# Cross attention widened from 77 to 128 key rows in the score and value products, with zeroed padding in the value stack

A Trainium2 kernel in raw Bass, reviewed for correctness before it was run.

## The reference

~~~python
import numpy as np
import jax
import jax.numpy as jnp
def _softmax(x, axis=-1):
    return jax.nn.softmax(x, axis=axis)
def _gelu(x):
    return jax.nn.gelu(x, approximate=True)
def _silu(x):
    return jax.nn.silu(x)
def _sigmoid(x):
    return jax.nn.sigmoid(x)
def _layernorm(x, axis=-1, eps=1e-05):
    m = jnp.mean(x, axis=axis, keepdims=True)
    v = jnp.var(x, axis=axis, keepdims=True)
    return (x - m) / jnp.sqrt(v + eps)
def _scatter_add(tgt, idx, src, axis=0):
    return tgt.at[idx].add(src)
def _segment_sum(src, seg, n):
    return jax.ops.segment_sum(src, seg, n)
kernel_name = 'mk_xattn_seq_d1_seqx_r4_59fe81'
def setup_inputs(seed: int=0):
    np.random.seed(seed)
    _w = jnp.asarray
    def _rec_inputs():
        import jax
        import jax.numpy as jnp
        _rk = jax.random.key(seed)
        x = -0.0002928 + 1 * jax.random.normal(jax.random.fold_in(_rk, 1), (2, 1024, 256), jnp.float32)
        _lenS = 1024 - jax.random.randint(jax.random.fold_in(_rk, 7), (2,), 0, max(1, 1024 // 4) + 1, jnp.int32)
        _lenS2 = 77 - jax.random.randint(jax.random.fold_in(_rk, 8), (2,), 0, max(1, 77 // 4) + 1, jnp.int32)
        _ctx_1024P = jax.random.normal(jax.random.fold_in(_rk, 11), (2, 16, 256), jnp.float32)
        _ctx_1024c = jax.random.dirichlet(jax.random.fold_in(_rk, 511), 0.3 * jnp.ones((16,), jnp.float32), (2, 77))
        _ctx_1024t = jnp.einsum('bsk,bkd->bsd', _ctx_1024c, _ctx_1024P)
        _ctx_1024t = _ctx_1024t * jax.lax.rsqrt(jnp.mean(jnp.square(_ctx_1024t)) + 1e-12) * 0.953939
        ctx_1024 = -1.39393e-06 + 0.999914 * (_ctx_1024t + 0.3 * jax.random.normal(jax.random.fold_in(_rk, 611), (2, 77, 256), jnp.float32))
        return (x, ctx_1024)
    x, ctx_1024 = _rec_inputs()
    def _L0_xattn_setup():
        import jax, jax.numpy as jnp
        import numpy as np
        B, T, TE, C, H = (2, 512, 512, 256, 16)
        DH = C // H
        EPS = 1e-05
        def _ln(x, g, b):
            mu = jnp.mean(x, axis=-1, keepdims=True)
            var = jnp.mean((x - mu) ** 2, axis=-1, keepdims=True)
            return (x - mu) * jax.lax.rsqrt(var + EPS) * g + b
        def _mha(xn, kv_src, Wq, bq, Wk, bk, Wv, bv, causal):
            q = jnp.einsum('btc,hcd->bhtd', xn, Wq) + bq[None, :, None, :]
            k = jnp.einsum('bsc,hcd->bhsd', kv_src, Wk) + bk[None, :, None, :]
            v = jnp.einsum('bsc,hcd->bhsd', kv_src, Wv) + bv[None, :, None, :]
            scale = DH ** (-0.5)
            scores = jnp.einsum('bhtd,bhsd->bhts', q, k) / scale
            if causal:
                Tq, Ts = (scores.shape[-2], scores.shape[-1])
                mask = jnp.tril(jnp.ones((Tq, Ts), dtype=bool))
                scores = jnp.where(mask[None, None], scores, -jnp.inf)
            attn = jax.nn.softmax(scores, axis=-1)
            out = jnp.einsum('bhts,bhsd->bhtd', attn, v)
            b_, h_, t_, d_ = out.shape
            return out.transpose(0, 2, 1, 3).reshape(b_, t_, h_ * d_)
        key = jax.random.key(seed)
        ks = jax.random.split(key, 24)
        s = 0.02
        d = {'x': jax.random.normal(ks[0], (B, T, C), jnp.float32), 'encoder_out': jax.random.normal(ks[1], (B, TE, C), jnp.float32), 'Wq_s': jax.random.normal(ks[2], (H, C, DH)) * s, 'bq_s': jnp.zeros((H, DH)), 'Wk_s': jax.random.normal(ks[3], (H, C, DH)) * s, 'bk_s': jnp.zeros((H, DH)), 'Wv_s': jax.random.normal(ks[4], (H, C, DH)) * s, 'bv_s': jnp.zeros((H, DH)), 'W1': jax.random.normal(ks[5], (C, C)) * s, 'b1': jnp.zeros((C,)), 'g1': jnp.ones((C,)), 'be1': jnp.zeros((C,)), 'Wq_c': jax.random.normal(ks[6], (H, C, DH)) * s, 'bq_c': jnp.zeros((H, DH)), 'Wk_c': jax.random.normal(ks[7], (H, C, DH)) * s, 'bk_c': jnp.zeros((H, DH)), 'Wv_c': jax.random.normal(ks[8], (H, C, DH)) * s, 'bv_c': jnp.zeros((H, DH)), 'W2': jax.random.normal(ks[9], (C, C)) * s, 'b2': jnp.zeros((C,)), 'g2': jnp.ones((C,)), 'be2': jnp.zeros((C,)), 'g3': jnp.ones((C,)), 'be3': jnp.zeros((C,)), 'Wf1': jax.random.normal(ks[10], (C, 4 * C)) * s, 'bf1': jnp.zeros((4 * C,)), 'Wf2': jax.random.normal(ks[11], (4 * C, C)) * s, 'bf2': jnp.zeros((C,))}
        return d
    _L0_xattn_all = _L0_xattn_setup()
    _L0_xattn_in = {k: v for k, v in _L0_xattn_all.items() if k in ('Wq_s', 'bq_s', 'Wk_s', 'bk_s', 'Wv_s', 'bv_s', 'W1', 'b1', 'g1', 'be1', 'Wq_c', 'bq_c', 'Wk_c', 'bk_c', 'Wv_c', 'bv_c', 'W2', 'b2', 'g2', 'be2', 'g3', 'be3', 'Wf1', 'bf1', 'Wf2', 'bf2')}
    del _L0_xattn_all
    return {'x': x, 'ctx_1024': ctx_1024, 'L0_xattn_Wq_s': _L0_xattn_in['Wq_s'], 'L0_xattn_bq_s': _L0_xattn_in['bq_s'], 'L0_xattn_Wk_s': _L0_xattn_in['Wk_s'], 'L0_xattn_bk_s': _L0_xattn_in['bk_s'], 'L0_xattn_Wv_s': _L0_xattn_in['Wv_s'], 'L0_xattn_bv_s': _L0_xattn_in['bv_s'], 'L0_xattn_W1': _L0_xattn_in['W1'], 'L0_xattn_b1': _L0_xattn_in['b1'], 'L0_xattn_g1': _L0_xattn_in['g1'], 'L0_xattn_be1': _L0_xattn_in['be1'], 'L0_xattn_Wq_c': _L0_xattn_in['Wq_c'], 'L0_xattn_bq_c': _L0_xattn_in['bq_c'], 'L0_xattn_Wk_c': _L0_xattn_in['Wk_c'], 'L0_xattn_bk_c': _L0_xattn_in['bk_c'], 'L0_xattn_Wv_c': _L0_xattn_in['Wv_c'], 'L0_xattn_bv_c': _L0_xattn_in['bv_c'], 'L0_xattn_W2': _L0_xattn_in['W2'], 'L0_xattn_b2': _L0_xattn_in['b2'], 'L0_xattn_g2': _L0_xattn_in['g2'], 'L0_xattn_be2': _L0_xattn_in['be2'], 'L0_xattn_g3': _L0_xattn_in['g3'], 'L0_xattn_be3': _L0_xattn_in['be3'], 'L0_xattn_Wf1': _L0_xattn_in['Wf1'], 'L0_xattn_bf1': _L0_xattn_in['bf1'], 'L0_xattn_Wf2': _L0_xattn_in['Wf2'], 'L0_xattn_bf2': _L0_xattn_in['bf2']}
def reference(x, ctx_1024, L0_xattn_Wq_s, L0_xattn_bq_s, L0_xattn_Wk_s, L0_xattn_bk_s, L0_xattn_Wv_s, L0_xattn_bv_s, L0_xattn_W1, L0_xattn_b1, L0_xattn_g1, L0_xattn_be1, L0_xattn_Wq_c, L0_xattn_bq_c, L0_xattn_Wk_c, L0_xattn_bk_c, L0_xattn_Wv_c, L0_xattn_bv_c, L0_xattn_W2, L0_xattn_b2, L0_xattn_g2, L0_xattn_be2, L0_xattn_g3, L0_xattn_be3, L0_xattn_Wf1, L0_xattn_bf1, L0_xattn_Wf2, L0_xattn_bf2):
    import jax
    import jax.numpy as jnp
    def _L0_xattn_ref(x, encoder_out, Wq_s, bq_s, Wk_s, bk_s, Wv_s, bv_s, W1, b1, g1, be1, Wq_c, bq_c, Wk_c, bk_c, Wv_c, bv_c, W2, b2, g2, be2, g3, be3, Wf1, bf1, Wf2, bf2):
        import jax, jax.numpy as jnp
        import numpy as np
        B, T, TE, C, H = (2, 512, 512, 256, 16)
        DH = C // H
        EPS = 1e-05
        def _ln(x, g, b):
            mu = jnp.mean(x, axis=-1, keepdims=True)
            var = jnp.mean((x - mu) ** 2, axis=-1, keepdims=True)
            return (x - mu) * jax.lax.rsqrt(var + EPS) * g + b
        def _mha(xn, kv_src, Wq, bq, Wk, bk, Wv, bv, causal):
            q = jnp.einsum('btc,hcd->bhtd', xn, Wq) + bq[None, :, None, :]
            k = jnp.einsum('bsc,hcd->bhsd', kv_src, Wk) + bk[None, :, None, :]
            v = jnp.einsum('bsc,hcd->bhsd', kv_src, Wv) + bv[None, :, None, :]
            scale = DH ** (-0.5)
            scores = jnp.einsum('bhtd,bhsd->bhts', q, k) / scale
            if causal:
                Tq, Ts = (scores.shape[-2], scores.shape[-1])
                mask = jnp.tril(jnp.ones((Tq, Ts), dtype=bool))
                scores = jnp.where(mask[None, None], scores, -jnp.inf)
            attn = jax.nn.softmax(scores, axis=-1)
            out = jnp.einsum('bhts,bhsd->bhtd', attn, v)
            b_, h_, t_, d_ = out.shape
            return out.transpose(0, 2, 1, 3).reshape(b_, t_, h_ * d_)
        xn1 = _ln(x, g1, be1)
        sa = _mha(xn1, xn1, Wq_s, bq_s, Wk_s, bk_s, Wv_s, bv_s, causal=True)
        x = x + (sa @ W1 + b1)
        xn2 = _ln(x, g2, be2)
        ca = _mha(xn2, encoder_out, Wq_c, bq_c, Wk_c, bk_c, Wv_c, bv_c, causal=False)
        x = x + (ca @ W2 + b2)
        xn3 = _ln(x, g3, be3)
        ff = jax.nn.relu(xn3 @ Wf1 + bf1) @ Wf2 + bf2
        return x + ff
    x = _L0_xattn_ref(x, ctx_1024, L0_xattn_Wq_s, L0_xattn_bq_s, L0_xattn_Wk_s, L0_xattn_bk_s, L0_xattn_Wv_s, L0_xattn_bv_s, L0_xattn_W1, L0_xattn_b1, L0_xattn_g1, L0_xattn_be1, L0_xattn_Wq_c, L0_xattn_bq_c, L0_xattn_Wk_c, L0_xattn_bk_c, L0_xattn_Wv_c, L0_xattn_bv_c, L0_xattn_W2, L0_xattn_b2, L0_xattn_g2, L0_xattn_be2, L0_xattn_g3, L0_xattn_be3, L0_xattn_Wf1, L0_xattn_bf1, L0_xattn_Wf2, L0_xattn_bf2)
    return x
_drawn_inputs = setup_inputs
def setup_inputs(seed=0):
    import zlib
    import numpy as np
    out = dict(_drawn_inputs(seed))
    spreads = {'L0_xattn_bq_s': (0.0, 0.8),
     'L0_xattn_bk_s': (0.0, 0.8),
     'L0_xattn_bv_s': (0.0, 0.1),
     'L0_xattn_b1': (0.0, 0.1),
     'L0_xattn_g1': (1.0, 0.6),
     'L0_xattn_be1': (0.0, 0.743),
     'L0_xattn_bq_c': (0.0, 0.41),
     'L0_xattn_bk_c': (0.0, 0.8),
     'L0_xattn_bv_c': (0.0, 0.273),
     'L0_xattn_b2': (0.0, 0.1),
     'L0_xattn_g2': (1.0, 0.6),
     'L0_xattn_be2': (0.0, 0.8),
     'L0_xattn_g3': (1.0, 0.555),
     'L0_xattn_be3': (0.0, 0.571),
     'L0_xattn_bf1': (0.0, 0.1),
     'L0_xattn_bf2': (0.0, 0.1)}
    factors = {}
    for name, (base, spread) in spreads.items():
        noise = np.random.default_rng([zlib.crc32(name.encode()), seed]).standard_normal(out[name].shape)
        drawn = base * np.exp(spread * noise) if base else spread * noise
        out[name] = jnp.asarray(drawn.astype(out[name].dtype))
    for name, factor in factors.items():
        out[name] = (out[name] * factor).astype(out[name].dtype)
    return out
~~~

## The kernel before

This version passed the check below.

Parts that the change does not touch are left out, as marked.

~~~python
from contextlib import ExitStack
import concourse.bass as bass
from concourse import mybir
ALU = mybir.AluOpType
ACT = mybir.ActivationFunctionType
AX = mybir.AxisListType
F32 = mybir.dt.float32
F32R = mybir.dt.float32r
BF16 = mybir.dt.bfloat16
P = 128
B, T, C, H, D = 2, 1024, 256, 16, 16
S_CTX = 77
FF = 4 * C
EPS = 1e-5
HI, LO = 0, 1
PASSES = [(HI, HI), (HI, LO), (LO, HI)]
KC = C // P
CHUNK = 512
CT = CHUNK // P
NCH = B * T // CHUNK
TILES = T // P
GH = 4
NG = B * H // GH
GW = GH * D
PARTS = 3
QP = [0, 0, 0, 1, 1, 2]
KP = [0, 1, 2, 0, 1, 0]
ROWS = D * len(QP)
ROWS_S = ROWS + PARTS
SCALE = float(D) ** 0.5
NEG = -1e30
BANK = 512
M_BANKS = 3
S_BANKS = 3
P_SLOTS = 3
BQ_S, BK_S, BQ_C, BK_C, G1, BE1, G2, BE2, G3, BE3, BF1 = 0, 2, 4, 6, 8, 10, 12, 14, 16, 18, 20
NCOLS = 20 + FF // P
BV_S, B1, BV_C, B2, BF2 = range(5)
W1, WQ_C, W2 = 0, C, 2 * C
class Attention:
    def __init__(self, causal, keys, buffers, lead, gap, rows):
        self.causal, self.keys, self.nb = causal, keys, buffers
        self.kt = -(-keys // P)
# ... lines 44 to 106 left out
    def unit_width(self, u):
        ui, _, k = self.units[u]
        return min(BANK, self.steps[ui][1] - k * BANK)
    def unit_index(self, g, ui):
        return g * len(self.units) + sum(u[0] < ui for u in self.units)
    def behind(self, what, g, u):
        lag, unit = self.moves[what]
        return g - lag if g >= lag and u == unit else None
    def left(self, what):
        return range(NG - self.moves[what][0], NG)
# ... lines 117 to 123 left out
SELF = Attention(True, T, buffers=3, lead=1.35, gap=0.12, rows=[(6.8, 6.9, 7.15), (7.3, 7.4, 7.6)])
CROSS = Attention(False, S_CTX, buffers=5, lead=2.3, gap=0.5, rows=[(7.05, 7.15, 7.55), (7.6, 7.7, 7.99)])
ACT_NORMS = [0, 1, 2, 3, 2 * NCH, 2 * NCH + 1]
SELF_EARLY = [14, 18, 22, 26, 30, 36, 44]
CROSS_EARLY = [12, 16]
# ... lines 129 to 131 left out
def build(nc, x, w_qkv, w_ctx, w_mid, w_f1, w_f2, ctx_t, cols, rows, out):
    x_d = x.rearrange("b t c -> (b t) c").rearrange("(n p) c -> p n c", p=P)
    out_d = out.rearrange("b t c -> (b t) c").rearrange("(n p) c -> p n c", p=P)
    q_dram = nc.dram_tensor("q_parts", (PARTS, NG, GW, T), BF16).ap()
    k_dram = nc.dram_tensor("k_parts", (PARTS, NG, GW, T), BF16).ap()
    qc_dram = nc.dram_tensor("qc_parts", (PARTS, NG, GW, T), BF16).ap()
    recip_dram = nc.dram_tensor("recip_rows", (2, NG // 2, 2 * GH, T), F32).ap()
    kc_dram = nc.dram_tensor("kc_parts", (PARTS, NG, GW, S_CTX), BF16).ap()
    with ExitStack() as ctx:
        def sb(name, shape, dt=F32):
            return ctx.enter_context(nc.sbuf_tensor(name, shape, dt))
        def sem(name):
            return ctx.enter_context(nc.semaphore(name))
# ... lines 145 to 151 left out
        neghalf = sb("neghalf", [P, CT])
        arena_h = sb("arena_h", [P, NG // 2 * T])
        heads_out = arena_h[:, :].rearrange("p (g t) -> p g t", g=NG // 2)
        recips = sb("recips", [P, T])
        sums = sb("sums", [P, 2 * GH * T // P])
        n_qkv, n_ctx = KC * 3 * C, KC * 2 * C
        wqkv = arena_h[:, 0:n_qkv].rearrange("p (k n) -> p k n", k=KC)
        wctx = arena_h[:, n_qkv:n_qkv + n_ctx].rearrange("p (k n) -> p k n", k=KC)
        ctxt = arena_h[:, n_qkv + n_ctx:n_qkv + n_ctx + KC * B * S_CTX].rearrange("p (k n) -> p k n", k=KC)
        with ExitStack() as self_only:
            arena_v = self_only.enter_context(nc.sbuf_tensor("arena_v", [P, NG * TILES * GW], F32))
        wf1_low = sb("wf1_low", [P, KC, FF], F32R)
        sb("wf2_place", [P, FF // P, C])
        v_self = arena_v[:, :].rearrange("p (g i c) -> p g i c", g=NG, i=TILES)
        wf1 = arena_v[:, 0:KC * FF].rearrange("p (k n) -> p k n", k=KC)
        wf2 = arena_v[:, KC * FF:2 * KC * FF].rearrange("p (k n) -> p k n", k=FF // P)
        v_ctx = sb("v_ctx", [S_CTX, NG, GW])
        wf1_high = sb("wf1_high", [P, KC, FF], F32R)
        wf1r = (wf1_high[:, :, :], wf1_low[:, :, :])
        v_group = sb("v_group", [P, 3, TILES, GH, 32])
        out_t = sb("out_t", [P, T])
        max_a = sb("max_a", [P, 2, GH, TILES])
        max_b = sb("max_b", [P, 2, GH, 4])
        neg_m = sb("neg_m", [P, GH * TILES])
        neg_r = sb("neg_r", [P, GH * TILES])
        shift = sb("shift", [P, PARTS, GH * TILES], BF16)
        shift_t = sb("shift_t", [PARTS * GH * TILES, P], BF16)
        parts = sb("parts", [P, 4, PARTS, CHUNK], BF16)
        stats = sb("stats", [P, CT, 6])
        mean_var = sb("mean_var", [P, 2, CT, 2])
        veps = sb("veps", [P, 2, CT])
        rstd = sb("rstd", [P, 2, CT])
        neg_mean = sb("neg_mean", [P, 2, CT])
        xn = sb("xn", [P, 2, CT, C])
        with ExitStack() as attention_only:
            stacks = attention_only.enter_context(nc.sbuf_tensor("stacks", [ROWS_S, 6, GH, T], BF16))
            arena_p = attention_only.enter_context(nc.sbuf_tensor("arena_p", [P, P_SLOTS * GH * T], F32))
        q_stack = stacks[:, 0:5, :, :]
        k_self = stacks[:, 3:6, :, :]
        k_ctx = stacks[:, 5, :, :].rearrange("p h t -> p (h t)")[:, 0:NG * GH * S_CTX]\
            .rearrange("p (g h t) -> p g h t", g=NG, h=GH)
        probs = arena_p[:, :].rearrange("p (s h t) -> p s h t", s=P_SLOTS, h=GH)
        wf2r = sb("wf2r", [P, 2, FF // P, C], F32R)
        hid_r = sb("hid_r", [P, 2, FF // P, CHUNK], F32R)
        xn_r = sb("xn_r", [P, 2, 2, KC, CHUNK], F32R)
        sb("scratch_place", [P, 4 * 1024])
        wqkv_r = sb("wqkv_r", [P, 2, KC, 3 * C], F32R)
        at = [4 * 1024]
        def scratch(*shape):
            n = 1
            for s in shape:
                n *= s
            a = arena_p[:, at[0]:at[0] + n]
            at[0] += n
            names = "abcd"[:len(shape)]
            if len(shape) == 1:
                return a
            return a.rearrange("p (" + " ".join(names) + ") -> p " + " ".join(names),
                               **{k: s for k, s in zip(names, shape)})
        xn_t = scratch(2, KC, CHUNK)
        rest = scratch(4, CHUNK)
        full = rest[:, 0:2, :]
        ps = ctx.enter_context(nc.psum_tensor("ps", [P, 8, 512], F32))
        acc = ps[:, 6:8, :].rearrange("p b (j c) -> p (b j) c", c=C)
        out_region = ps[:, 6:8, :].rearrange("p b n -> p (b n)")
        def m_bank(use):
            return ps[:, S_BANKS + use % M_BANKS, :]
        x_in = [sem(f"x_in{n}") for n in range(NCH)]
        wqkv_in, col_in, row_in, ctx_in, mid_in, ff_in = (sem(n) for n in
            ("wqkv_in", "col_in", "row_in", "ctx_in", "mid_in", "ff_in"))
        consts = sem("consts")
        ln_stats, ln_var, ln_veps, ln_rstd, ln_done = (sem(n) for n in
            ("ln_stats", "ln_var", "ln_veps", "ln_rstd", "ln_done"))
        ln_neg, ln_pow = sem("ln_neg"), sem("ln_pow")
        bias_added = sem("bias_added")
        tp_full, tp_read = sem("tp_full"), sem("tp_read")
        ring_full = sem("ring_full")
        acc_full, acc_read = sem("acc_full"), sem("acc_read")
        split_a, split_v, split_b, split_p = (sem(n) for n in ("split_a", "split_v", "split_b", "split_p"))
        half_in = sem("half_in")
        parts_out = [sem(f"parts_out{s}") for s in range(4)]
# ... lines 233 to 237 left out
        class Sems:
            def __init__(self, pre, a):
# ... lines 240 to 242 left out
                self.shift_in = [s(f"shift_in{p}") for p in range(a.nb)]
                self.v_set = s("v_set")
                self.max_full, self.max_read = s("max_full"), s("max_read")
                self.maxima = s("maxima")
# ... lines 247 to 262 left out
        U_KC, U_QC, U_H = 4 * NCH, 4 * NCH + 2, 4 * NCH + 2 + 2 * NCH
        def split_unit(u):
            if u < U_KC:
                n, s = divmod(u, 4)
                dst, c0 = (k_dram, BK_S) if s % 2 else (q_dram, BQ_S)
                hh = s // 2
            elif u < U_QC:
                hh = u - U_KC
                d = [kc_dram[:, 4 * b + 2 * hh:4 * b + 2 * hh + 2, :, :] for b in range(B)]
                return B * S_CTX, BK_C + hh, [(a.rearrange("p g r t -> (g r) p t"), b * S_CTX, S_CTX)
                                              for b, a in enumerate(d)]
            else:
                n, hh = divmod(u - U_QC, 2)
                dst, c0 = qc_dram, BQ_C
            b, t0 = n // 2, (n % 2) * CHUNK
            a = dst[:, 4 * b + 2 * hh:4 * b + 2 * hh + 2, :, t0:t0 + CHUNK]
            return CHUNK, c0 + hh, [(a.rearrange("p g r t -> (g r) p t"), 0, CHUNK)]
        def parts_landed(u):
            return 16 * sum(2 if U_KC <= v < U_QC else 1 for v in range(u % 4, u + 1, 4))
        def unit_bank(u):
            if u < U_KC:
# ... lines 284 to 291 left out
        def pack_heads(eng, s, g):
            eng.wait_ge(s.out_copied, g + 1)
            r0 = GW * (g % 2)
            for h in range(GH):
                eng.dma_start(heads_out[r0 + h * D:r0 + (h + 1) * D, g // 2, :],
                              out_t[2 * D * h:2 * D * h + D, :]).then_inc(s.heads_in, 16)
        block = ctx.enter_context(nc.Block())
        @block.sync
        def _(sp):
# ... lines 301 to 311 left out
            def store_parts(u):
                width, _, dsts = split_unit(u)
                sp.wait_ge(split_p, u + 1)
                for dst, c0, w in dsts:
                    sp.dma_start(dst, parts[:, u % 4, :, c0:c0 + w]).then_inc(parts_out[u % 4], 16)
            def load_blocks(src, dst, which, gs, arrived, lo=0, hi=None, blks=range(len(QP))):
                for blk in blks:
                    sp.dma_start(dst[blk * D:(blk + 1) * D, :, lo:hi],
                                 src[which[blk], gs, :, lo:hi].rearrange("g (h d) t -> d (g h) t", d=D))\
                        .then_inc(arrived, 16)
            def load_half(half):
                lo, hi = half * CHUNK, (half + 1) * CHUNK
                arrived = S1.q_in[0] if half else half_in
                for slot in range(2):
                    sp.wait_ge(parts_out[slot], parts_landed(4 * half + slot))
                load_blocks(q_dram, q_stack[:, 0, :, :], QP, slice(0, 1), arrived, lo, hi)
                load_blocks(k_dram, k_self[:, 0, :, :], KP, slice(0, 1), arrived, lo, hi)
            def load_stacks(a, s, g, blks=range(2 * len(QP))):
# ... lines 330 to 334 left out
                if a.causal:
                    load_blocks(k_dram, k_self[:, par, :, :], KP, slice(g, g + 1), s.q_in[par],
                                blks=[b - len(QP) for b in blks if b >= len(QP)])
            def attention(a, s, lo, hi=None):
                def load_shift(g):
                    sp.wait_ge(s.max_read, a.use_at["shift", g] + 1)
# ... lines 341 to 360 left out
                for op, *what in a.pe[lo:hi]:
# ... lines 362 to 370 left out
                    if a.causal and op == "score" and what[0] == NG - 1 and a.step_end(*what) == 1:
                        sp.wait_ge(S1.v_set, NG)
                        sp.dma_start(wf1, w_f1.rearrange("(k p) n -> p k n", p=P)).then_inc(ff_in, 16)
                        sp.dma_start(wf2, w_f2.rearrange("(k p) n -> p k n", p=P)).then_inc(ff_in, 16)
                    if op == "score" and what[0] and what[1] in a.load_at:
# ... lines 376 to 378 left out
                        if a.causal and what[0] == NG - 2 and blk < len(KP):
                            sp.wait_ge(S1.scores, len(a.units) * (NG - 2))
                            load_blocks(kc_dram, k_ctx.rearrange("p g h t -> p (g h) t"), KP, slice(0, NG), S2.k_in,
                                        blks=[blk])
                if hi is None:
                    if not a.causal:
                        pack_sums(sp, s, NG - 2)
# ... lines 386 to 392 left out
            def wait_parts(units):
                for slot in range(4):
                    sp.wait_ge(parts_out[slot], parts_landed(max(u for u in range(units) if u % 4 == slot)))
            for u in range(U_QC):
                if u in (NCH, 2 * NCH):
                    load_half(u // NCH - 1)
# ... lines 399 to 402 left out
            load_stacks(SELF, S1, 2)
            wait_parts(U_QC)
            attention(SELF, S1, 0)
            for n in range(NCH):
                if n == NCH - 1:
                    attention(CROSS, S2, 0, CROSS_EARLY[-1])
                store_parts(U_QC + 2 * n)
                store_parts(U_QC + 2 * n + 1)
                if n == 1:
                    wait_parts(U_QC + NCH)
                if n >= 1 and n < NCH - 1:
                    load_stacks(CROSS, S2, 2 * n - 2)
# ... lines 415 to 425 left out
        def _(pool):
            c = [0]
            def made(ins, n=1):
                ins.then_inc(consts, 1)
                c[0] += 1
            made(pool.memset(identf[:, :], 0.0))
# ... lines 432 to 446 left out
                        .then_inc(ln_neg, 1)
                pool.wait_ge(ln_veps, k + 1)
                pool.tensor_tensor(rstd[:, k % 2, :], veps[:, k % 2, :], neghalf[:, :], ALU.pow)\
                    .then_inc(ln_pow if k in ACT_NORMS else ln_rstd, 1)
                if k in ACT_NORMS:
                    pool.wait_ge(ln_pow, ACT_NORMS.index(k) + 1)
                    pool.wait_ge(ln_neg, ACT_NORMS.index(k) + 1)
                    pool.tensor_tensor(neg_mean[:, k % 2, :], neg_mean[:, k % 2, :], rstd[:, k % 2, :], ALU.mult)\
                        .then_inc(ln_rstd, 1)
            def add_bias(k):
                n = k % NCH
                r = (B1, B2, BF2)[k // NCH]
                pool.wait_ge(ln_done, CT * (k + 1))
                if k == 0:
                    pool.wait_ge(row_in, 16)
                for j in range(CT):
                    xt = xs[:, n * CT + j, :]
                    ins = pool.tensor_tensor(xt, xt, row[:, r, :], ALU.add)
                ins.then_inc(bias_added, 1)
            def third_parts(*units):
                for u in units:
                    width, _, _ = split_unit(u)
                    p = parts[:, u % 4, :, 0:width]
                    pool.wait_ge(split_b, u + 1)
                    pool.tensor_tensor(p[:, 2, :], rest[:, u % 4, 0:width], p[:, 1, :], ALU.subtract)\
                        .then_inc(split_p, 1)
            def weight_halves(high, low, w, done):
                pool.tensor_copy(high, w).then_inc(done, 1)
                pool.wait_ge(done, 1)
                pool.tensor_tensor(low, w, high, ALU.subtract).then_inc(done, 1)
            def attention(a, s, lo=0, hi=None):
                def set_v(g):
                    pool.wait_ge(acc_read, 2 * a_at["v", 1 + 2 * (g // (NG // B))] + 2 if a.causal
                                 else 2 * a_at["vc", 0] + 2)
                    if a.causal:
                        at_least(pool, s.pv, a.n_steps * (g - 2))
                        src = v_self[:, g, :, :].rearrange("p i (h d) -> p i h d", d=D)
                        dst = v_group[:, g % 3, :, :, 0:D]
                    else:
                        src = v_ctx[:, :, :].rearrange("p g (h d) -> p g h d", d=D)
                        dst = v_group[0:S_CTX, 0, :, :, 0:D]
                    pool.tensor_copy(dst, src).then_inc(s.v_set, 1)
                def split_shift(g):
                    pool.wait_ge(s.maxima, g + 1)
                    m = max_a[:, g % 2, :, :].rearrange("p h i -> p (h i)")
                    base = 5 * g
                    pool.tensor_scalar(neg_m[:, :], m, -1.0, None, ALU.mult).then_inc(s.shift_step, 1)
                    pool.wait_ge(s.shift_step, base + 1)
                    pool.tensor_copy(shift[:, 0, :], neg_m[:, :]).then_inc(s.shift_step, 1)
                    pool.wait_ge(s.shift_step, base + 2)
                    pool.tensor_tensor(neg_r[:, :], neg_m[:, :], shift[:, 0, :], ALU.subtract)\
                        .then_inc(s.shift_step, 1)
                    pool.wait_ge(s.shift_step, base + 3)
                    pool.tensor_copy(shift[:, 1, :], neg_r[:, :]).then_inc(s.shift_step, 1)
                    pool.wait_ge(s.shift_step, base + 4)
                    pool.tensor_tensor(shift[:, 2, :], neg_r[:, :], shift[:, 1, :], ALU.subtract)\
                        .then_inc(s.shift_step, 1)
                def mask(g, ui):
                    pool.wait_ge(s.exps, a.unit_index(g, ui + 1))
                    for i, q0, w, off in a.steps[ui][0]:
                        blk = probs[:, a.probs_slot(g, ui), :, off:off + P]
                        pool.affine_select(out=blk, in_=blk, compare_op=ALU.is_ge, fill=0.0, base=0,
                                           pattern=[[0, GH], [1, P]], channel_multiplier=-1).then_inc(s.masked, 1)
                if lo == 0:
                    set_v(0)
                for op, *what in a.pe[lo:hi]:
                    if op == "m" and a.uses[what[0]] == ("chunk", a.uses[what[0]][1], len(a.chunks) - 1):
                        g = a.uses[what[0]][1]
                        split_shift(g)
                        if not a.causal and g in (NG - 5, NG - 4):
                            add_bias(NCH + 2 + g - (NG - 5))
                        if not a.causal and g == NG - 1:
                            pool.wait_ge(ff_in, 32)
                            weight_halves(*wf1r, wf1, wf1_halves)
                    if op == "norm":
                        ln_root((NCH if a.causal else 2 * NCH) + what[0])
                    if op == "score" and a.causal and a.step_end(*what) is not None:
                        mask(what[0], a.step_end(*what))
                        if a.step_end(*what) == 0 and what[0] + 1 < NG:
                            set_v(what[0] + 1)
            made(pool.memset(v_group[:, :, :, :, D:32], 1.0))
            def low_half(k):
                for kc in range(KC):
# ... lines 530 to 547 left out
            pool.wait_ge(bias_added, NCH)
            made(pool.memset(k_self[ROWS:ROWS_S, :, :, :], 1.0))
            pool.wait_ge(consts, 9)
            third_parts(*range(12, U_QC))
            attention(SELF, S1)
            add_bias(NCH)
            add_bias(NCH + 1)
            third_parts(*range(U_QC, U_QC + 4))
            ln_root(NCH + 2)
            ln_root(NCH + 3)
            third_parts(U_QC + 4, U_QC + 5)
            attention(CROSS, S2, 0, CROSS_EARLY[1])
            third_parts(U_QC + 6, U_QC + 7)
            attention(CROSS, S2, CROSS_EARLY[1])
            pool.wait_ge(S2.pv, CROSS.n_steps * NG)
# ... lines 563 to 570 left out
        def _(act):
            def copy_norm(k):
                i, p = k, k % 2
                gcol, bcol = ((G1, BE1), (G2, BE2), (G3, BE3))[k // NCH]
                for kc in range(KC):
# ... lines 576 to 578 left out
                    if kc == 0 and NCH + 2 <= k < 2 * NCH:
                        act.wait_ge(ring_full, U_QC + 2 * (k - NCH - 2) + 2)
                    if kc == 0 and 2 * NCH + 2 <= k:
                        act.wait_ge(ring_full, U_H + 8 * (k - 2 * NCH - 2) + 8)
# ... lines 583 to 585 left out
                    if k >= 2 * NCH or k < NCH:
                        nc.scalar.activation(xn_r[:, HI, p, kc, :], ps[:, kc, :], ACT.Identity,
                                             scale=col[:, gcol + kc:gcol + kc + 1],
                                             bias=col[:, bcol + kc:bcol + kc + 1]).then_inc(xn_full, 1)
                    nc.scalar.activation(xn_t[:, p, kc, :], ps[:, kc, :], ACT.Identity,
                                         scale=col[:, gcol + kc:gcol + kc + 1],
                                         bias=col[:, bcol + kc:bcol + kc + 1]).then_inc(tp_read, 1)
# ... lines 593 to 610 left out
            def attention(a, s):
                def exp(g, u):
                    ui, h, k = a.units[u]
                    unit, width = len(a.units) * g + u, a.unit_width(u)
                    if u == 0 or a.units[u - 1][0] != ui:
                        at_least(act, s.pv, a.n_steps * g + ui - P_SLOTS + 1)
                    act.wait_ge(s.scores, unit + 1)
                    nc.scalar.activation(probs[0:a.kp, a.probs_slot(g, ui), h, k * BANK:k * BANK + width],
                                         ps[0:a.kp, unit % S_BANKS, 0:width], ACT.Exp, scale=SCALE)\
# ... lines 620 to 656 left out
            split(range(4 * (NCH - 1), U_QC))
            act.wait_ge(split_p, U_QC)
            act.wait_ge(acc_full, 2 * a_at["vc", 0] + 2)
            act.wait_ge(tp_full, 2 * NCH)
# ... lines 661 to 663 left out
            for n in range(NCH):
                if n >= 2:
                    copy_norm(NCH + n)
                split(range(U_QC + 2 * n, U_QC + 2 * n + 2))
            act.wait_ge(split_p, U_H)
            act.wait_ge(ring_full, U_H)
            attention(CROSS, S2)
# ... lines 671 to 687 left out
        def _(pe):
            def turn_norm(k):
                i, p = k, k % 2
                pe.wait_ge(ln_done, CT * (k + 1))
                for kc in range(KC):
                    at_least(pe, tp_read, 2 * (i - 1) + kc + 1)
                    for j in range(CT):
                        ins = nc.tensor.transpose(ps[:, kc, j * P:(j + 1) * P], xn[:, p, j, kc * P:(kc + 1) * P],
                                                  identf[:, :])
                    ins.then_inc(tp_full, 1)
            def ring_free(u):
                if u < U_KC:
# ... lines 700 to 709 left out
                elif u < U_H:
                    n, hh = divmod(u - U_QC, 2)
                    if hh and n >= 2:
                        pe.wait_ge(acc_read, 2 * a_at["w", 2 * NCH - 1] + 1)
# ... lines 714 to 717 left out
            def project(u, k, weights, rhs, width, n_terms=KC):
                ring_free(u)
                for t in range(n_terms):
                    ins = nc.tensor.matmul(ps[:, unit_bank(u), 0:width], weights(t), rhs(t),
                                           start=(t == 0), stop=(t == n_terms - 1))
                ins.then_inc(ring_full, 1)
            def rows_product(key, lhs_t, rhs, n_k):
                i = a_at[key]
                for half in range(2):
# ... lines 727 to 729 left out
                    if half == 0 and key == ("w", NCH + 2):
                        pe.wait_ge(split_v, U_QC + 4)
                    for j in (2 * half, 2 * half + 1):
                        for k in range(n_k):
                            ins = nc.tensor.matmul(acc[:, j, :], lhs_t(k, j), rhs(k), start=(k == 0),
                                                   stop=(k == n_k - 1))
                    ins.then_inc(acc_full, 1)
            def qkv(n):
                p = n % 2
# ... lines 739 to 752 left out
            def context():
                pe.wait_ge(ctx_in, 32)
                for hh in range(2):
                    project(U_KC + hh, 0, lambda kc: wctx[:, kc, hh * P:(hh + 1) * P], lambda kc: ctxt[:, kc, :],
                            B * S_CTX)
                i = a_at["vc", 0]
                pe.wait_ge(acc_read, 2 * i)
                pe.wait_ge(split_v, U_QC)
                for b in range(B):
                    for kc in range(KC):
                        ins = nc.tensor.matmul(acc[0:S_CTX, 2 * b, :], ctxt[:, kc, b * S_CTX:(b + 1) * S_CTX],
                                               wctx[:, kc, C:2 * C], start=(kc == 0), stop=(kc == KC - 1))
                    ins.then_inc(acc_full, 1)
            def attention(a, s, lo, hi=None):
                def k_rows(n, g, h, lo, hi):
                    return (k_self[0:n, g % a.nb, h, lo:hi] if a.causal else k_ctx[0:n, g, h, lo:hi])
                def chunk(use, g, c):
                    t, h0, nh, s0, w = a.chunks[c]
                    if c == 0 and g == 0 and a.causal:
                        pe.wait_ge(half_in, 16 * len(QP) * 2)
                    elif c == (a.late_chunk if g == 0 else 0):
                        pe.wait_ge(s.q_in[g % a.nb], 16 * len(QP) * (1 + a.causal) * (g // a.nb + 1))
                        if g == 0 and not a.causal:
                            pe.wait_ge(s.k_in, 16 * len(KP))
                    diagonal = a.causal and s0 + w == (t + 1) * P
                    for h in range(h0, h0 + nh):
                        o = (h - h0) * w
                        ins = nc.tensor.matmul(m_bank(use)[:, o:o + w],
                                               q_stack[0:ROWS, g % a.nb, h, t * P:(t + 1) * P],
                                               k_rows(ROWS, g, h, s0, s0 + w), start=True, stop=not diagonal)
                        if diagonal:
                            ins = nc.tensor.matmul(m_bank(use)[:, o + w - P:o + w], identb[:, :], maskb[:, :],
                                                   start=False, stop=True)
                    return ins
                def shift_rows(use, g):
                    pe.wait_ge(s.shift_step, 5 * (g + 1))
                    dst = m_bank(use).bitcast(BF16)[0:PARTS * GH * TILES, 0:P]
                    return nc.tensor.transpose(dst, shift[:, :, :].rearrange("p a b -> p (a b)"), identb[:, :])
                def rows(use, n, half):
                    pe.wait_ge(s.heads_done, KC)
                    if a.causal and n == 0:
                        pe.wait_ge(mid_in, 16)
                    w0 = W1 if a.causal else W2
                    for j in range(2):
                        t0 = n * CHUNK + (2 * half + j) * P
                        for kc in range(KC):
                            ins = nc.tensor.matmul(m_bank(use)[:, j * C:(j + 1) * C], heads_out[:, kc, t0:t0 + P],
                                                   wmid[:, kc, w0:w0 + C], start=(kc == 0), stop=(kc == KC - 1))
                    return ins
                def score(g, u):
                    ui, h, k = a.units[u]
                    unit = len(a.units) * g + u
                    if u == 0:
                        pe.wait_ge(s.shift_in[g % a.nb], 16 * PARTS * (g // a.nb + 1))
                    at_least(pe, s.exps, unit - S_BANKS + 1)
                    for i, q0, w, off in a.steps[ui][0]:
                        lo, hi = max(off, k * BANK), min(off + w, (k + 1) * BANK)
                        if lo < hi:
                            keys = min(P, a.keys - i * P)
                            ins = nc.tensor.matmul(ps[0:keys, unit % S_BANKS, lo - k * BANK:hi - k * BANK],
                                                   k_rows(ROWS_S, g, h, i * P, i * P + keys),
                                                   q_stack[:, g % a.nb, h, q0 + lo - off:q0 + hi - off],
                                                   start=True, stop=True)
                    ins.then_inc(s.scores, 1)
                def product(g, ui):
                    if a.causal:
                        pe.wait_ge(s.masked, a.masks(g, ui))
                    else:
                        pe.wait_ge(s.exps, a.unit_index(g, ui + 1))
                    if ui == 0:
                        pe.wait_ge(s.v_set, g + 1 if a.causal else 1)
                        at_least(pe, s.out_copied, g)
                    slot = a.probs_slot(g, ui)
                    for i, q0, w, off in a.steps[ui][0]:
                        for bank in range(2):
                            lo, hi = max(q0, BANK * bank), BANK * (bank + 1)
                            if lo >= hi:
                                continue
                            last = i == a.kt - 1 or a.causal and bank == 0 and i == 3
                            for h in range(GH):
                                v = v_group[0:a.kp, g % 3, i, h, :] if a.causal else v_group[0:a.kp, 0, g, h, :]
                                o = off + lo - q0
                                ins = nc.tensor.matmul(out_region[32 * h:32 * h + 32, lo:hi], v,
                                                       probs[0:a.kp, slot, h, o:o + hi - lo],
                                                       start=(i == 0), stop=last, skip_group_check=True)
                    ins.then_inc(s.pv, 1)
                for op, *what in a.pe[lo:hi]:
                    if op == "score":
                        score(*what)
                    elif op == "product":
                        product(*what)
                    elif op == "m":
                        use = what[0]
                        kind, *of = a.uses[use]
                        at_least(pe, s.max_read, use - M_BANKS + 1)
                        {"chunk": chunk, "shift": shift_rows, "rows": rows}[kind](use, *of)\
                            .then_inc(s.max_full, 1)
            pe.wait_ge(consts, 7)
            for k in range(NCH):
                turn_norm(k)
                if k:
                    qkv(k - 1)
            attention(SELF, S1, SELF.late_chunk, SELF_EARLY[0])
            qkv(NCH - 1)
            attention(SELF, S1, SELF_EARLY[4], SELF_EARLY[5])
            context()
            attention(SELF, S1, SELF_EARLY[5], SELF_EARLY[6])
            pe.wait_ge(split_v, U_QC)
            pe.wait_ge(acc_read, 2 * a_at["vc", 0] + 2)
            pe.wait_ge(consts, 9)
            attention(SELF, S1, SELF_EARLY[6])
            pe.wait_ge(S1.max_read, len(SELF.uses))
            pe.wait_ge(S1.exps, NG * len(SELF.units))
            def heads_product(k, s, w0):
                b, t0 = k % NCH // 2, k % 2 * CHUNK
                pe.wait_ge(s.heads_done, KC * (b + 1))
                rows_product(("w", k), lambda kc, j: heads_out[:, KC * b + kc, t0 + j * P:t0 + (j + 1) * P],
                             lambda kc: wmid[:, kc, w0:w0 + C], KC)
            def qc(n):
                k = NCH + n
                pe.wait_ge(tp_read, 2 * k + 2)
                for hh in range(2):
                    project(U_QC + 2 * n + hh, k, lambda kc: wmid[:, kc, WQ_C + hh * P:WQ_C + (hh + 1) * P],
                            lambda kc: xn_t[:, k % 2, kc, :], CHUNK)
            turn_norm(NCH)
# ... lines 878 to 904 left out
            def hidden(n):
                k = 2 * NCH + n
                pe.wait_ge(xn_low, KC * (n + 1))
                for f in range(FF // P):
# ... lines 909 to 911 left out
                    for i, (kc, hw, hx) in enumerate(terms):
                        ins = nc.tensor.matmul(ps[:, 2 + u % 4, :], wf1r[hw][:, kc, f * P:(f + 1) * P],
                                               xn_r[:, hx, k % 2, kc, :], start=(i == 0),
                                               stop=(i == len(terms) - 1))
                    ins.then_inc(ring_full, 1)
            for n in range(NCH):
                hidden(n)
# ... lines 919 to 924 left out
        def _(dve):
            def ln_sums(k):
# ... lines 927 to 932 left out
                for j in range(CT):
                    ins = nc.vector.bn_aggr(mean_var[:, p, j, :], stats[:, j, :])
                ins.then_inc(ln_var, 1)
            def ln_apply(k):
                n, p = k % NCH, k % 2
# ... lines 938 to 950 left out
            def add_v(n):
                b, i0 = n // 2, (n % 2) * CT
                for half in range(2):
                    dve.wait_ge(acc_full, 2 * a_at["v", n] + half + 1)
                    for j in (2 * half, 2 * half + 1):
                        dst = v_self[:, 4 * b:4 * b + 4, i0 + j, :]
                        ins = nc.vector.tensor_tensor(dst, acc[:, j, :].rearrange("p (g c) -> p g c", g=4),
                                                      row[:, BV_S, :].rearrange("p (g c) -> p g c", g=4), ALU.add)
                    ins.then_inc(acc_read, 1)
            def add_half(bank, n, half):
                xt = xs[:, n * CT + 2 * half:n * CT + 2 * half + 2, :]
                return nc.vector.tensor_tensor(xt, bank, xt, ALU.add)
            def add_rows(key, n, bias_k):
# ... lines 964 to 968 left out
                dve.wait_ge(acc_read, 2 * i + 2)
            def attention(a, s, lo, hi=None):
                def chunk(use, g, c):
                    t, h0, nh, s0, w = a.chunks[c]
# ... lines 973 to 1001 left out
                def divide_heads(g):
                    if g % 2 == 0:
                        return
                    dve.wait_ge(s.recips_in, 16 * (g // 2 + 1))
                    dve.wait_ge(s.heads_in, 16 * GH * (g + 1))
                    o = heads_out[:, g // 2, :]
                    nc.vector.tensor_tensor(o, o, recips[:, :], ALU.mult).then_inc(s.heads_done, 1)
# ... lines 1009 to 1100 left out
def kernel(x, ctx_1024, **w):
# ... lines 1102 to 1123 left out
    args = [nc.dram_tensor(f"in_{k}", v.shape, mybir.dt.from_np(v.dtype), kind="ExternalInput").ap()
            for k, v in arrays.items()]
    out = nc.dram_tensor("out", (B, T, C), F32, kind="ExternalOutput").ap()
# ... lines 1127 to 1130 left out
~~~

## The change

Cross attention has 77 context keys, so its score and value matmuls used 77-row operands. The change makes both full height. The score matmul takes 128 consecutive columns of the packed context-key row, running into the next heads' keys, and the value matmul contracts over all 128 partitions of `probs` and `v_group`. Rows 77 to 127 of the value stack, including its ones columns, are set to zero, so whatever finite values lie in the extra probability rows add nothing to the outputs or the softmax sums.

~~~diff
--- before.py
+++ after.py
@@ -187,10 +187,10 @@
             stacks = attention_only.enter_context(nc.sbuf_tensor("stacks", [ROWS_S, 6, GH, T], BF16))
             arena_p = attention_only.enter_context(nc.sbuf_tensor("arena_p", [P, P_SLOTS * GH * T], F32))
         q_stack = stacks[:, 0:5, :, :]
         k_self = stacks[:, 3:6, :, :]
-        k_ctx = stacks[:, 5, :, :].rearrange("p h t -> p (h t)")[:, 0:NG * GH * S_CTX]\
-            .rearrange("p (g h t) -> p g h t", g=NG, h=GH)
+        k_ctx_row = stacks[:, 5, :, :].rearrange("p h t -> p (h t)")
+        k_ctx = k_ctx_row[:, 0:NG * GH * S_CTX].rearrange("p (g h t) -> p g h t", g=NG, h=GH)
         probs = arena_p[:, :].rearrange("p (s h t) -> p s h t", s=P_SLOTS, h=GH)
         wf2r = sb("wf2r", [P, 2, FF // P, C], F32R)
         hid_r = sb("hid_r", [P, 2, FF // P, CHUNK], F32R)
         xn_r = sb("xn_r", [P, 2, 2, KC, CHUNK], F32R)
@@ -482,8 +482,12 @@
                         at_least(pool, s.pv, a.n_steps * (g - 2))
                         src = v_self[:, g, :, :].rearrange("p i (h d) -> p i h d", d=D)
                         dst = v_group[:, g % 3, :, :, 0:D]
                     else:
+                        pool.wait_ge(split_p, U_QC + 6)
+                        pool.memset(v_group[64:P, 0, :, :, :], 0.0).then_inc(s.v_set, 1)
+                        pool.wait_ge(s.v_set, 1)
+                        pool.memset(v_group[0:S_CTX, 0, :, :, D:32], 1.0).then_inc(s.v_set, 1)
                         src = v_ctx[:, :, :].rearrange("p g (h d) -> p g h d", d=D)
                         dst = v_group[0:S_CTX, 0, :, :, 0:D]
                     pool.tensor_copy(dst, src).then_inc(s.v_set, 1)
                 def split_shift(g):
@@ -807,11 +811,12 @@
                     at_least(pe, s.exps, unit - S_BANKS + 1)
                     for i, q0, w, off in a.steps[ui][0]:
                         lo, hi = max(off, k * BANK), min(off + w, (k + 1) * BANK)
                         if lo < hi:
-                            keys = min(P, a.keys - i * P)
-                            ins = nc.tensor.matmul(ps[0:keys, unit % S_BANKS, lo - k * BANK:hi - k * BANK],
-                                                   k_rows(ROWS_S, g, h, i * P, i * P + keys),
+                            at = (g * GH + h) * S_CTX
+                            ins = nc.tensor.matmul(ps[:, unit % S_BANKS, lo - k * BANK:hi - k * BANK],
+                                                   k_rows(ROWS_S, g, h, i * P, (i + 1) * P) if a.causal
+                                                   else k_ctx_row[0:ROWS_S, at:at + P],
                                                    q_stack[:, g % a.nb, h, q0 + lo - off:q0 + hi - off],
                                                    start=True, stop=True)
                     ins.then_inc(s.scores, 1)
                 def product(g, ui):
@@ -819,9 +824,9 @@
                         pe.wait_ge(s.masked, a.masks(g, ui))
                     else:
                         pe.wait_ge(s.exps, a.unit_index(g, ui + 1))
                     if ui == 0:
-                        pe.wait_ge(s.v_set, g + 1 if a.causal else 1)
+                        pe.wait_ge(s.v_set, g + 1 if a.causal else 3)
                         at_least(pe, s.out_copied, g)
                     slot = a.probs_slot(g, ui)
                     for i, q0, w, off in a.steps[ui][0]:
                         for bank in range(2):
@@ -829,12 +834,12 @@
                             if lo >= hi:
                                 continue
                             last = i == a.kt - 1 or a.causal and bank == 0 and i == 3
                             for h in range(GH):
-                                v = v_group[0:a.kp, g % 3, i, h, :] if a.causal else v_group[0:a.kp, 0, g, h, :]
+                                v = v_group[0:a.kp, g % 3, i, h, :] if a.causal else v_group[:, 0, g, h, :]
                                 o = off + lo - q0
                                 ins = nc.tensor.matmul(out_region[32 * h:32 * h + 32, lo:hi], v,
-                                                       probs[0:a.kp, slot, h, o:o + hi - lo],
+                                                       probs[:, slot, h, o:o + hi - lo],
                                                        start=(i == 0), stop=last, skip_group_check=True)
                     ins.then_inc(s.pv, 1)
                 for op, *what in a.pe[lo:hi]:
                     if op == "score":
~~~

## The check

The check is the build for the chip, then a run in the instruction-level simulator with its race detector on. The run must end, and the outputs must be finite and agree with the reference within bounds. The ways it can end:

A. it passes
B. a data race: two accesses to the same memory (SBUF, PSUM or DRAM) that nothing orders, a PSUM bank conflict among them
C. a semaphore race: a wait that different increments can meet, or an increment or clear that is not ordered with a wait and can change what the wait sees
D. deadlock or hang: instructions wait on each other for ever, whether the build finds the cycle, the simulator stops, or the run times out
E. NaN or inf turns up in an output or on the way
F. wrong values: finite, but they differ from the reference by more than the check allows
G. a read of memory that was never written or still holds another tile's data, or an access out of bounds
H. the build refuses the kernel: no space, an operand or instruction that the hardware rules do not allow, or a check of the builder such as low-precision accumulation
I. the chip stops the program with an error

## The review, before the run

**Score operand bounds.** `at = (g * GH + h) * S_CTX` is at most 31·77 = 2387, so the slice ends at 2515. `k_ctx_row` has 4096 columns.
- Columns 2464 to 2514 lie past the context keys. They still hold `k_self[:, 2]` from self group 5, and rows 96 to 98 hold the 1.0 memset. All of it is written and finite.
- `S2.k_in` is awaited for all six blocks before the first score, so neighbouring heads' keys have landed.
- Odd element starts occurred before, and bf16 needs only 2-byte alignment.
- The local `at` in `score` does not touch the list `at` that `scratch` uses.

**Score PSUM.** The output now also covers partitions 77 to 127 of banks 0 to 2.
- `exp` still reads `ps[0:a.kp]`. The old output had 77 rows, so `kp` cannot exceed 77 here.
- `at_least(pe, s.exps, unit - S_BANKS + 1)` orders bank reuse.
- Earlier visible users of these banks take all partitions, so orderings that held for rows 0 to 76 also hold for quadrant 3.

**Value stack.** Pool zeroes `[64:P, 0]`, waits for `v_set` 1, sets ones on `[0:77, D:32]`, then copies V into `[0:77, 0:D]`.
- The overlap on rows 64 to 76 is ordered by the wait. The last two writes are disjoint in columns.
- Rows 0 to 76 end with V and ones, and rows 77 to 127 end at zero, so the softmax sums stay over 77 keys.
- Partition 64 is an aligned start.

**Semaphores.** S2's `v_set` gets exactly three increments, all from Pool, because `set_v(0)` runs only when `lo == 0`. PE waits for 3, so it needs all of them.
- `pool.wait_ge(split_p, U_QC + 6)` waits on Pool's own work. `third_parts` through unit `U_QC + 5` was issued just before, which gives exactly that count. It cannot block on a later instruction, and it retires Pool's older writes to `v_group`.

**WAR on `v_group` slot 0.** Its last self reader is the product of group 6.
- Before `set_v`, Pool passes `ln_root(NCH + 3)`. That depends on batch 1's output projection, which PE issues after every self product.

**Probability rows 77 to 127.** `exp` does not write these rows during cross attention, and PE now reads them. This place deserves the least trust, because zero times NaN is NaN.
- Slot 1 overlays `xn_t` and `rest`, 2048 columns each, so the whole slot is written and finite.
- ACT waits `split_p >= U_H` and `ring_full >= U_H` before its first cross exp. PE's wait on `s.exps` therefore follows every writer of that scratch.
- Slots 0 and 2 hold self-attention probabilities. Masked entries that could overflow are replaced by `affine_select`.
- Coverage depends on the step packing, which is not shown. Pairing key tiles as 0, 1+7, 2+6, 3+5, 4 gives five steps of widths 1024, 1024, 1024, 1024, 512. Five is coprime with three slots, so each slot is written to full width.
- Consecutive packing (0, 1, 2, 3, 4+5, 6+7) gives six steps. Slot 2 would then see only widths 768 and 384. `wqkv_r` covers its first 3072 columns, but head 3 from column 768 up would never have been written. The cross groups that use slot 2 would produce NaN.
- `unit_width`'s `min` and the `last` rule on tile 7 hint at consecutive order. Full 1024-wide units suit the rest of the design better.

**Later writers.** `xn_r`, `xn_t` and `hid_r` overwrite these regions after cross attention's reads of them with full-partition instructions. They already had to follow PE's reads of rows 0 to 76, and the wider reads are the same instructions. The extra key columns fall in the same 2 KiB row of `hid_r` as the old ones.

**Build.** Matmul shapes are K=99, M=128 and K=128, M=32, both already used by self attention. No allocation changes.

Chances: A 67, B 6, C 2, D 2, E 13, F 2, G 5, H 2, I 1.

Forecast: A

## The result

The version read memory that it had not written, or went out of bounds.

~~~text
RuntimeError: Attempt to read data for sbuf tensor arena_p (id: 38) accessed memory that's potentially conflicting with
  - wqkv_r (line 142, 
~~~

## The repair

A later version passed the same check. Against the failing version:

~~~diff
--- before.py
+++ after.py
@@ -547,18 +547,22 @@
             third_parts(*range(4, 8))
             low_half(3)
             add_bias(2)
             third_parts(*range(8, 12))
             add_bias(3)
             pool.wait_ge(bias_added, NCH)
             made(pool.memset(k_self[ROWS:ROWS_S, :, :, :], 1.0))
             pool.wait_ge(consts, 9)
             third_parts(*range(12, U_QC))
+            pool.wait_ge(acc_full, 2 * a_at["v", NCH - 1] + 2)
+            pool.wait_ge(split_p, U_QC)
+            made(pool.memset(probs[64:P, 2, :, SELF.steps[2][1]:T], 0.0))
+            pool.wait_ge(consts, 10)
             attention(SELF, S1)
             add_bias(NCH)
             add_bias(NCH + 1)
             third_parts(*range(U_QC, U_QC + 4))
             ln_root(NCH + 2)
             ln_root(NCH + 3)
             third_parts(U_QC + 4, U_QC + 5)
             attention(CROSS, S2, 0, CROSS_EARLY[1])
             third_parts(U_QC + 6, U_QC + 7)
~~~

## Why

The fault lies in the widened read in `product`:

`probs[:, slot, h, o:o + hi - lo],`

Before the change this operand was `probs[0:a.kp, ...]`, so PE read only rows that cross attention's own `exp` had written. `exp` still writes `probs[0:a.kp, ...]`. From the change on, PE also reads rows 77 to 127. Those rows keep whatever an earlier phase left, and the zeroed rows of `v_group` do not alter what the read itself touches.

**What lies there.** `attention_only` closes right after `stacks` and `arena_p` are allocated, so the tensors declared next overlay them. In 4-byte columns, `stacks` takes 6·4·1024/2 = 12288. `wf2r` (4096) and `hid_r` (8192) fill exactly that. Over `arena_p` then come:

- `xn_r`, 4096 columns, on slot 0.
- `scratch_place`, 4096 columns, on slot 1.
- `wqkv_r`, 3072 columns, on heads 0 to 2 of slot 2.

The tool message confirms the overlay: a read through `arena_p` met bytes still assigned to `wqkv_r`.

**What self attention rewrites.** Self attention writes all 128 rows, but only to each step's width. The packing code is left out. The repair clears slot 2 from `SELF.steps[2][1]` to `T`, which would be empty if that step were 1024 wide. Ascending steps 0, 1, 2, 3, 4+5, 6+7 fit, with widths 1024, 896, 768, 640, 896 and 384. Six steps over three slots keep steps 2 and 5 in slot 2 in every group, so no self-attention exp reaches its columns 768 to 1023.

- Slot 0 gets the full width from step 0.
- Slot 1 is written past 896 through `xn_t` and `rest`, which are views of `arena_p` itself.

**The failing read.** Within a cross product using slot 2, the `bank` loop is outside the `h` loop. Bank 0 reads columns 0 to 511, which self attention wrote. Bank 1 with `h = 0` then reads columns 512 to 1023, where 768 upward still belong to `wqkv_r`. That fits the name in the message. Head 3's columns 768 to 1023 lie beyond `wqkv_r`; by the code shown nothing had written them, so they would probably fail too (not run).

**The repair.** `made(pool.memset(probs[64:P, 2, :, SELF.steps[2][1]:T], 0.0))` writes these bytes through `arena_p` for all four heads. Self attention never reaches these columns of slot 2, so the zeros last. Rows 64 to 76 are overwritten by the cross exp.

`pool.wait_ge(acc_full, 2 * a_at["v", NCH - 1] + 2)` holds the memset until PE has finished the last chunk's V product, presumably the last read of the old weights; the body of `qkv` is left out. `pool.wait_ge(consts, 10)` retires the memset before Pool goes on. Pool's later `v_set` increments carry that order to PE, and its `split_p` increments carry it to ACT.

This is a cure: the part of the padded rows that nothing had rewritten through `arena_p` now holds defined zeros, and the rest holds earlier finite values. The role of `pool.wait_ge(split_p, U_QC)` is not settled by the lines shown.

Also unsettled are the exact value of `SELF.steps[2][1]`, the group in which the read failed, and the rest of the cut message.

## On a chip

For heads 0 to 2 the stale bytes should be finite weight halves multiplied by zero V rows, so they would do no harm. Head 3's never-written columns would do harm if they held a NaN or infinity, since zero times either is NaN and would reach that head's outputs. This rests on the code's layout and ordinary floating-point arithmetic; no chip run is shown.

## The review in hindsight

The review found the place and the arithmetic. It called `probs` rows 77 to 127 the least trusted spot, worked out that consecutive packing leaves slot 2 at "widths 768 and 384", and saw that `wqkv_r` covers the first 3072 columns. It then forecast A.

The step that went wrong is "Full 1024-wide units suit the rest of the design better." That picked an unseen packing by taste. The packing code is left out, but the visible code spoke against the pairing. Under it every width is a multiple of 512, so the `min` in `unit_width` would never bind. `last = i == a.kt - 1` would also set `stop` on tile 7 before tiles 2 to 6. The review noted both hints and set them aside.

A second slip concerns the letter. Under the packing that fits, the review expected NaN from head 3, and treated the columns under `wqkv_r` as covered. Written and finite is not enough: the simulator refuses bytes that still belong to another tensor. In the loop order, head 0's bank 1 read meets them before head 3. The suspicion should therefore have pointed to G rather than E.

## What to carry to other kernels

When an operand is widened into padding that a zero factor is meant to cancel, find the last writer of every padded byte, per slot, head and column. Take the widest write each rotating slot ever gets: if the step count is a multiple of the slot count, a slot never sees the wider steps of the others. Where tensors overlay one another, also check through which tensor the bytes were written, because the simulator can refuse a read of another tensor's leftovers, as it did here. Zero the padding explicitly, after the old tensor's last reader and ordered before the new read.
